# A change to a kernel

A Trainium2 kernel in Tile for eight cores. Each change is traced through the code before it is run; then its result is given, and at the end why.

## The inputs

From the reference program:

~~~python
kernel_name = 'mk_adj_resnorm_d2_adj_r2_be95af'
~~~

The reference program's inputs, by name, type and shape, before any split over the cores:

~~~text
x: bfloat16 [64, 128, 384]
adj: bfloat16 [64, 128, 128]
L0_gnn_W_left: bfloat16 [2, 384, 384]
L0_gnn_W_right: bfloat16 [2, 384, 384]
L0_gnn_W_lin: bfloat16 [2, 384, 384]
L0_gnn_b_lin: bfloat16 [2, 384]
L0_gnn_ln_a: bfloat16 [2, 384]
L0_gnn_ln_b: bfloat16 [2, 384]
L1_gnn_Wq: bfloat16 [384, 384]
L1_gnn_Wk: bfloat16 [384, 384]
L1_gnn_Wv: bfloat16 [384, 384]
L1_gnn_bv: bfloat16 [384]
L1_gnn_Wo: bfloat16 [384, 384]
L1_gnn_bo: bfloat16 [384]
~~~

## The kernel

This version passes the check below.

~~~python
import math
from contextlib import ExitStack
from concourse import mybir
import concourse.tile as tile
from concourse.libnrt import PhysicalAddress, get_dma_mask_from_physical, logical_to_physical_core_id
BF = mybir.dt.bfloat16
F32 = mybir.dt.float32
AF = mybir.ActivationFunctionType
OP = mybir.AluOpType
CORES = ("core_a", "core_b", "hbm")
H = 384
NB = 8
SIZES = (1, 1, 1, 1, 1, 1, 1, 1)
NS = len(SIZES)
FIRST = [sum(SIZES[:s]) for s in range(NS)]
TEMPER_INV = float(1.0 / (384.0 ** 0.5))
SCALE = float(384.0 ** -0.5)
BESSEL = float((384.0 / 383.0) ** 0.5)
LOGK = -22.0
KS = float(math.exp(LOGK))
LAT = {"PE": 197.0, "ACT": 155.0, "DVE": 135.0, "POOL": 85.0, "SP": 0.0}
STAGGER = 4000.000000
BANKS = {"b": 8}
BIAS = {"DVE": 200.000000, "POOL": 300.000000}
def input_shard_spec():
    return {"x": (CORES, None, None), "adj": (CORES, None, None)}
class Task:
    __slots__ = ("eng", "fn", "deps", "acq", "rel", "s", "succ", "cp", "ndep", "ready", "idx")
    def __init__(self, eng, fn, deps, acq, rel, s, ready, idx):
        self.eng, self.fn, self.acq, self.rel, self.s, self.ready, self.idx = eng, fn, acq, rel, s, ready, idx
        self.deps = [d for d in deps if d is not None]
        self.succ, self.cp, self.ndep = [], 0.0, len(self.deps)
        for d in self.deps:
            d.succ.append(self)
class Plan:
    def __init__(self):
        self.tasks = []
    def add(self, eng, fn, deps=(), acq=None, rel=None, s=0, ready=0.0):
        t = Task(eng if isinstance(eng, dict) else dict([eng]), fn, deps, acq, rel, s, ready, len(self.tasks))
        self.tasks.append(t)
        return t
    def run(self):
        for t in reversed(self.tasks):
            t.cp = min(t.eng.values()) + max([d.cp for d in t.succ], default=0.0) + max(LAT[e] for e in t.eng)
        free = {}
        slots = {k: [0.0] * n for k, n in BANKS.items()}
        pending = [t for t in self.tasks if t.ndep == 0]
        left = len(self.tasks)
        while left:
            best = None
            for t in pending:
                ready = t.ready
                if t.acq:
                    have = sorted(slots[t.acq[0]])
                    if len(have) < t.acq[1]:
                        continue
                    ready = max(ready, have[t.acq[1] - 1])
                e, d = min(t.eng.items(), key=lambda q: max(ready, free.get(q[0], 0.0)) + q[1] + BIAS.get(q[0], 0.0))
                st = max([ready] + list(free.values())) if e == "ALL" else max(ready, free.get(e, 0.0))
                key = (st, -(t.cp - t.s), t.idx)
                if best is None or key < best[0]:
                    best = (key, t, e, st, d)
            assert best is not None, "the banks are all held"
            _, t, e, st, d = best
            pending.remove(t)
            left -= 1
            if t.acq:
                have = sorted(slots[t.acq[0]])
                slots[t.acq[0]] = have[t.acq[1]:]
            end = st + d
            if e == "ALL":
                for g in ("PE", "ACT", "DVE", "POOL"):
                    free[g] = end
            else:
                free[e] = end
            if t.rel:
                slots[t.rel[0]] += [end + LAT[e]] * t.rel[1]
            if t.fn is not None:
                t.fn(e)
            for c in t.succ:
                c.ndep -= 1
                c.ready = max(c.ready, end + (LAT[e] if e != "PE" or "PE" not in c.eng else 0.0))
                if c.ndep == 0:
                    pending.append(c)
        return max(free.values())
def mm(n, k=1):
    return k * (0.515 * n + 3.0)
def act(n, ptr=0, sb=False):
    return 0.833 * n + (92.0 if sb else 50.0) + 93.0 * ptr
def dve(n, x=1.0):
    return 1.04 * n / x + 65.0
def kernel(tc: tile.TileContext, ins: dict, outs: list) -> None:
    nc = tc.nc
    out = outs[0]
    V, S, G, PE = nc.vector, nc.scalar, nc.gpsimd, nc.tensor
    plan = Plan()
    add = plan.add
    with ExitStack() as es:
        cst = es.enter_context(tc.sbuf_pool(name="cst", bufs=1))
        big = es.enter_context(tc.sbuf_pool(name="big", bufs=1))
        wk = es.enter_context(tc.sbuf_pool(name="wk", bufs=4))
        sm = es.enter_context(tc.sbuf_pool(name="sm", bufs=8))
        ps = es.enter_context(tc.psum_pool(name="ps", bufs=8))
        def bank(shape, dt=F32):
            return ps.tile(shape, dt, name="bk", tag="b", bufs=8)
        x_sb = cst.tile([128, NB, H], BF, name="x_sb")
        adj_sb = cst.tile([128, NB, 128], BF, name="adj_sb")
        w = {}
        at = {}
        xin = ins["x"].rearrange("b p f -> p b f")
        ain = ins["adj"].rearrange("b p f -> p b f")
        clock = [1280.0]
        def arrive(key, busy):
            clock[0] += busy
            at[key] = clock[0] + 1000.0
        def span(s):
            return slice(FIRST[s], FIRST[s] + SIZES[s])
        def load_w(key, src, eng):
            w[key] = cst.tile([128, 3, H], BF, name="w_" + key)
            eng.dma_start(out=w[key][:], in_=src.rearrange("(c p) h -> p c h", p=128))
            arrive(key, 880)
        def load_bc(key, src, eng):
            w[key] = cst.tile([128, H], BF, name="w_" + key)
            eng.dma_start(out=w[key][:], in_=src.rearrange("(o f) -> o f", o=1).broadcast_to([128, H]))
            arrive(key, 380)
        def load_col(key, dst, src):
            nc.sync.dma_start(out=dst, in_=src.rearrange("(c p) -> p c", p=128), allow_slow_non_contiguous=True)
            arrive(key, 280)
        def load_x(s, eng):
            eng.dma_start(out=x_sb[:, span(s)], in_=xin[:, span(s)])
            arrive("x%d" % s, 295 * SIZES[s])
        def per_stream(name, shape):
            return [big.tile(shape(SIZES[s]), BF, name="%s%d" % (name, s)) for s in range(NS)]
        hl = per_stream("hl", lambda g: [128, g, H + 1])
        vv = per_stream("vv", lambda g: [128, g, 12, 33])
        hT = per_stream("hT", lambda g: [128, 3, g * 128])
        gT = per_stream("gT", lambda g: [128, 3, 2, g * 128])
        qk = per_stream("qk", lambda g: [128, 3, 2, g * 128])
        adjT = per_stream("adjT", lambda g: [128, g, 128])
        M2 = per_stream("M2", lambda g: [128, g, 2, 128])
        EA = per_stream("EA", lambda g: [128, g, 128])
        x1 = per_stream("x1", lambda g: [128, g, H])
        sends = per_stream("sd", lambda g: [128, g, H])
        wT = {}
        def load_wT(key, src):
            wT[key] = cst.tile([128, 3, H], BF, name="wT_" + key)
            nc.sync.dma_start_transpose(out=wT[key][:], in_=src[:, :])
            arrive("T" + key, 1250)
        def load_xT(s):
            nc.sync.dma_start_transpose(out=hT[s][:], in_=ins["x"][span(s)].rearrange("b p f -> (b p) f"))
            arrive("xT%d" % s, 400 * SIZES[s])
        def load_adjT(s):
            nc.sync.dma_start_transpose(out=adjT[s][:].rearrange("p b n -> p (b n)"), in_=ins["adj"][span(s)].rearrange("b p f -> (b p) f"))
            arrive("aT%d" % s, 150 + 125 * SIZES[s])
        abT = cst.tile([128, 2, 3], BF, name="abT")
        bvT = cst.tile([128, 3], BF, name="bvT")
        def load_adj(s):
            nc.sync.dma_start(out=adj_sb[:, span(s)], in_=ain[:, span(s)])
            arrive("adj%d" % s, 110 + 180 * SIZES[s])
            load_adjT(s)
        load_xT(0)
        load_w("L0", ins["L0_gnn_W_left"][0], nc.scalar)
        load_w("R0", ins["L0_gnn_W_right"][0], nc.scalar)
        load_adj(0)
        load_wT("N0", ins["L0_gnn_W_lin"][0])
        load_bc("bl0", ins["L0_gnn_b_lin"][0], nc.sync)
        load_xT(1)
        load_adj(1)
        load_col("aT", abT[:, 0], ins["L0_gnn_ln_a"][0])
        load_col("bT", abT[:, 1], ins["L0_gnn_ln_b"][0])
        load_w("L1", ins["L0_gnn_W_left"][1], nc.sync)
        load_xT(2)
        load_adj(2)
        load_w("R1", ins["L0_gnn_W_right"][1], nc.sync)
        load_wT("N1", ins["L0_gnn_W_lin"][1])
        for s in range(3, NS):
            load_xT(s)
            load_adj(s)
        load_bc("bl1", ins["L0_gnn_b_lin"][1], nc.sync)
        load_bc("a1", ins["L0_gnn_ln_a"][1], nc.sync)
        load_bc("b1", ins["L0_gnn_ln_b"][1], nc.sync)
        load_x(0, nc.sync)
        for k, n in (("q", "Wq"), ("k", "Wk"), ("v", "Wv"), ("o", "Wo")):
            load_wT(k, ins["L1_gnn_" + n])
        load_col("bv", bvT[:], ins["L1_gnn_bv"])
        load_bc("bo", ins["L1_gnn_bo"], nc.sync)
        for s in range(1, NS):
            load_x(s, nc.sync)
        ident = cst.tile([128, 128], BF, name="ident")
        G.memset(ident[:], 1.0)
        heat = bank([128, 128])
        for _ in range(30):
            PE.matmul(heat[:], lhsT=ident[:], rhs=ident[:], start=True, stop=True)
        G.affine_select(out=ident[:], in_=ident[:], compare_op=OP.is_equal, fill=0.0, base=0, pattern=[[-1, 128]], channel_multiplier=1)
        half = cst.tile([128, 2], F32, name="half")
        nhalf = cst.tile([128, 2], F32, name="nhalf")
        G.memset(half[:], 0.5)
        logk = cst.tile([128, 1], F32, name="logk")
        G.memset(logk[:], LOGK)
        G.memset(nhalf[:], -0.5)
        abF = cst.tile([128, 2, 3], F32, name="abF")
        for s in range(NS):
            G.memset(hl[s][:, :, H:H + 1], 1.0)
            G.memset(vv[s][:, :, :, 32:33], 1.0)
        def copy(e, o, i):
            if e == "ACT":
                S.copy(out=o, in_=i)
            elif e == "DVE":
                V.tensor_copy(out=o, in_=i)
            else:
                G.tensor_copy(out=o, in_=i)
        ab_t = add(("DVE", 70), lambda e: V.tensor_copy(out=abF[:], in_=abT[:]), ready=at["bT"])
        nb1 = cst.tile([128, H], BF, name="nb1")
        nb1_t = add(("DVE", 170), lambda e: V.tensor_scalar(out=nb1[:], in0=w["b1"][:], scalar1=-1.0, scalar2=None, op0=OP.mult), ready=at["b1"])
        bob = {}
        def bo_pe(e):
            rep = wk.tile([128, 3, 128], BF, name="rep", bufs=1)
            V.tensor_copy(out=rep[:], in_=bvT[:].rearrange("p (c o) -> p c o", o=1).broadcast_to([128, 3, 128]))
            bob["p"] = p = bank([128, H])
            for c in range(3):
                PE.matmul(p[:], lhsT=rep[:, c, :], rhs=wT["o"][:, c, :], start=(c == 0), stop=(c == 2))
        bo_p = add(("PE", mm(H, 3)), bo_pe, acq=("b", 1), ready=max(at["bo"], at["To"]))
        bo_t = add(("DVE", dve(H)), lambda e: V.tensor_tensor(out=w["bo"][:], in0=bob["p"][:], in1=w["bo"][:], op=OP.add), [bo_p], rel=("b", 1))
        def tok_transpose(s, src_fn, deps, evac, ready=0.0):
            box = {}
            def pe(e):
                box["t"] = t = bank([128, 3, SIZES[s] * 128], BF)
                for c in range(3):
                    for b in range(SIZES[s]):
                        PE.transpose(t[:, c, b * 128:(b + 1) * 128], src_fn(b, c), ident[:])
            p = add(("PE", mm(128, 3 * SIZES[s])), pe, deps, acq=("b", 1), s=FIRST[s] * STAGGER, ready=ready)
            return evac(box, p)
        def stream(s):
            GB = SIZES[s]
            TOK = GB * 128
            bs = range(GB)
            T = lambda eng, fn, deps=(), **k: add(eng, fn, deps, s=FIRST[s] * STAGGER, **k)
            ht = []
            htr = at["xT%d" % s]
            m0 = T(("POOL", 90 + 130 * GB), lambda e: G.affine_select(out=M2[s][:, :, 0, :], in_=adjT[s][:], compare_op=OP.is_ge, fill=0.0, base=0, pattern=[[0, GB], [-1, 128]], channel_multiplier=1), ready=at["aT%d" % s])
            m1 = T(("POOL", 90 + 130 * GB), lambda e: G.affine_select(out=M2[s][:, :, 1, :], in_=adj_sb[:, span(s), :], compare_op=OP.is_gt, fill=0.0, base=0, pattern=[[0, GB], [1, 128]], channel_multiplier=-1), ready=at["adj%d" % s])
            xb_t = [T(("POOL", 866), lambda e, b=b: G.tensor_tensor(out=x_sb[:, FIRST[s] + b, :], in0=x_sb[:, FIRST[s] + b, :], in1=w["b1"][:], op=OP.add), ready=max(at["b1"], at["x%d" % s])) for b in bs]
            for l in range(2):
                gt = []
                for hc in range(3):
                    box = {}
                    def g_pe(e, hc=hc, box=box, l=l):
                        box["p"] = p = bank([128, 2, TOK])
                        for side, key in enumerate(("L%d" % l, "R%d" % l)):
                            for oc in range(3):
                                PE.matmul(p[:, side], lhsT=w[key][:, oc, hc * 128:(hc + 1) * 128], rhs=hT[s][:, oc, :], start=(oc == 0), stop=(oc == 2))
                    p = T(("PE", mm(TOK, 6)), g_pe, ht, acq=("b", 1), ready=max(at["R%d" % l], htr))
                    gt.append(T({"ACT": act(2 * TOK), "DVE": dve(2 * TOK)}, lambda e, hc=hc, box=box: copy(e, gT[s][:, hc], box["p"][:]), [p], rel=("b", 1)))
                hlt = []
                for b in bs:
                    box = {}
                    def h_pe(e, b=b, box=box, l=l):
                        box["p"] = p = bank([128, H])
                        for hc in range(3):
                            PE.matmul(p[:], lhsT=hT[s][:, hc, b * 128:(b + 1) * 128], rhs=wT["N%d" % l][:, hc, :], start=(hc == 0), stop=(hc == 2))
                    p = T(("PE", mm(H, 3)), h_pe, ht, acq=("b", 1), ready=max(at["TN%d" % l], htr))
                    hlt.append(T(("DVE", dve(H)), lambda e, b=b, box=box, l=l: V.tensor_tensor(out=hl[s][:, b, 0:H], in0=box["p"][:], in1=w["bl%d" % l][:], op=OP.add), [p], rel=("b", 1), ready=at["bl%d" % l]))
                st = {}
                def u_pe(e, st=st):
                    st["u"] = up = bank([128, GB, 2, 128])
                    for b in bs:
                        for hc in range(3):
                            PE.matmul(up[:, b], lhsT=hT[s][:, hc, b * 128:(b + 1) * 128], rhs=gT[s][:, hc, :, b * 128:(b + 1) * 128], start=(hc == 0), stop=(hc == 2))
                def prod(e, st=st):
                    st["prod"] = t = wk.tile([128, GB, 2, 128], BF, name="prod")
                    V.tensor_tensor(out=t[:], in0=st["u"][:], in1=M2[s][:], op=OP.mult)
                def usum(e, st=st):
                    st["us"] = t = wk.tile([128, GB, 128], BF, name="us")
                    eng = V if e == "DVE" else G
                    eng.tensor_tensor(out=t[:], in0=st["prod"][:, :, 0, :], in1=st["prod"][:, :, 1, :], op=OP.add)
                def uexp(e, st=st):
                    st["ex"] = t = wk.tile([128, GB, 128], BF, name="ex")
                    S.activation(out=t[:], in_=st["us"][:], func=AF.Exp, scale=TEMPER_INV, bias=logk[:])
                def emul(e, st=st):
                    st["eT"] = t = wk.tile([128, GB, 128], BF, name="eT")
                    eng = V if e == "DVE" else G
                    eng.tensor_tensor(out=t[:], in0=st["ex"][:], in1=adjT[s][:], op=OP.mult)
                p = T(("PE", mm(256, 3 * GB)), u_pe, gt + ht, acq=("b", 1))
                p = T(("DVE", dve(2 * TOK)), prod, [p, m0, m1], rel=("b", 1))
                p = T({"DVE": dve(TOK, 2), "POOL": 90 + 2.08 * TOK}, usum, [p])
                p = T(("ACT", act(TOK, 1, True)), uexp, [p])
                et = T({"DVE": dve(TOK, 2), "POOL": 90 + 2.08 * TOK}, emul, [p])
                st["mv"], st["den"], st["c"], st["z"] = [None], [None], [None] * GB, [None] * GB
                ln = []
                for b in bs:
                    def c_pe(e, b=b, st=st):
                        st["c"][b] = c = bank([128, H + 1])
                        PE.matmul(c[:], lhsT=st["eT"][:, b, :], rhs=hl[s][:, b, :], start=True, stop=True)
                    def c_st(e, b=b, st=st):
                        if st["mv"][0] is None:
                            st["mv"][0] = sm.tile([128, GB, 2], F32, name="mv")
                            st["den"][0] = sm.tile([128, GB], F32, name="den")
                        c = st["c"][b]
                        q = sm.tile([128, 6], F32, name="st")
                        V.bn_stats(out=q[:], in_=c[:, 0:H])
                        V.bn_aggr(out=st["mv"][0][:, b, :], in_=q[:])
                        V.tensor_scalar(out=st["den"][0][:, b:b + 1], in0=c[:, H:H + 1], scalar1=1e-10 * KS, scalar2=1e-3, op0=OP.add, op1=OP.mult)
                    p = T(("PE", mm(H)), c_pe, [et, hlt[b]], acq=("b", 1))
                    ln.append(T(("DVE", 732), c_st, [p]))
                def powr(e, st=st):
                    st["sd"] = t = sm.tile([128, GB], F32, name="sdv")
                    G.tensor_tensor(out=t[:], in0=st["mv"][0][:, :, 1], in1=half[:, 0:GB], op=OP.pow)
                def small(e, st=st):
                    rr = sm.tile([128, GB], F32, name="rr")
                    V.scalar_tensor_tensor(out=rr[:], in0=st["sd"][:], scalar=BESSEL, in1=st["den"][0][:], op0=OP.mult, op1=OP.add)
                    st["r"] = r = sm.tile([128, GB], F32, name="r")
                    V.reciprocal(out=r[:], in_=rr[:])
                    st["nb"] = nb = sm.tile([128, GB], F32, name="nb")
                    V.scalar_tensor_tensor(out=nb[:], in0=st["mv"][0][:, :, 0], scalar=-1.0, in1=r[:], op0=OP.mult, op1=OP.mult)
                p = T(("POOL", 345 + 160 * GB), powr, ln)
                p = T(("DVE", 477), small, [p])
                zt = []
                for b in bs:
                    def zf(e, b=b, st=st):
                        st["z"][b] = z = wk.tile([128, H], BF, name="z", bufs=10)
                        if e == "ACT":
                            S.activation(out=z[:], in_=st["c"][b][:, 0:H], func=AF.Identity, scale=st["r"][:, b:b + 1], bias=st["nb"][:, b:b + 1])
                        else:
                            V.tensor_scalar(out=z[:], in0=st["c"][b][:, 0:H], scalar1=st["r"][:, b:b + 1], scalar2=st["nb"][:, b:b + 1], op0=OP.mult, op1=OP.add)
                    zt.append(T({"ACT": act(H, 2), "DVE": 585}, zf, [p], rel=("b", 1)))
                if l == 0:
                    def relu(box, p):
                        r = []
                        for c in range(3):
                            r.append(T(("ACT", act(TOK, 2)), lambda e, c=c: S.activation(out=hT[s][:, c, :], in_=box["t"][:, c, :], func=AF.Relu, scale=abF[:, 0, c:c + 1], bias=abF[:, 1, c:c + 1]), [p, ab_t], rel=("b", 1) if c == 2 else None))
                        return r
                    ht = tok_transpose(s, lambda b, c, st=st: st["z"][b][:, c * 128:(c + 1) * 128], zt, relu)
            xs = [x_sb[:, FIRST[s] + b, :] for b in bs]
            ea = T(("ACT", act(TOK, 0, True)), lambda e: S.activation(out=EA[s][:], in_=adjT[s][:], func=AF.Exp), ready=at["aT%d" % s])
            f = {"mv": [None]}
            ln = []
            for b in bs:
                z = lambda b=b, st=st: st["z"][b]
                def m1f(e, z=z):
                    (V if e == "DVE" else G).tensor_tensor(out=z()[:], in0=z()[:], in1=w["a1"][:], op=OP.mult)
                def a1f(e, z=z):
                    V.tensor_tensor(out=z()[:], in0=z()[:], in1=nb1[:], op=OP.max)
                def resid(e, z=z, b=b):
                    (V if e == "DVE" else G).tensor_tensor(out=xs[b], in0=z()[:], in1=xs[b], op=OP.add)
                def stats(e, b=b):
                    if f["mv"][0] is None:
                        f["mv"][0] = sm.tile([128, GB, 2], F32, name="mvx")
                    q = sm.tile([128, 6], F32, name="st")
                    V.bn_stats(out=q[:], in_=xs[b])
                    V.bn_aggr(out=f["mv"][0][:, b, :], in_=q[:])
                p = T({"DVE": dve(H, 2), "POOL": 866}, m1f, [zt[b]], ready=at["b1"])
                p = T(("DVE", dve(H, 2)), a1f, [p, nb1_t])
                p = T({"DVE": dve(H, 2), "POOL": 866}, resid, [p, xb_t[b]])
                ln.append(T(("DVE", 671), stats, [p]))
            def pw(e):
                f["r"] = r = sm.tile([128, GB], F32, name="rx")
                G.tensor_scalar(out=r[:], in0=f["mv"][0][:, :, 1], scalar1=1e-5, scalar2=None, op0=OP.add)
                G.tensor_tensor(out=r[:], in0=r[:], in1=nhalf[:, 0:GB], op=OP.pow)
            p = T(("POOL", 740 + 160 * GB), pw, ln)
            x1t = []
            for b in bs:
                x1t.append(T({"DVE": 290}, lambda e, b=b: (V if e == "DVE" else G).tensor_scalar(out=x1[s][:, b, :], in0=xs[b], scalar1=f["mv"][0][:, b, 0:1], scalar2=f["r"][:, b:b + 1], op0=OP.subtract, op1=OP.mult), [p]))
            trp = []
            def ev(box, p):
                trp.append(p)
                return [T({"DVE": dve(3 * TOK, 2), "ACT": act(3 * TOK)}, lambda e: copy(e, hT[s][:], box["t"][:]), [p], rel=("b", 1))]
            ht = tok_transpose(s, lambda b, c: x1[s][:, b, c * 128:(c + 1) * 128], x1t, ev)
            x1b = [T({"POOL": 866, "DVE": dve(H, 2)}, lambda e, b=b: (V if e == "DVE" else G).tensor_tensor(out=x1[s][:, b, :], in0=x1[s][:, b, :], in1=w["bo"][:], op=OP.add), [trp[0], bo_t]) for b in bs]
            qkt = []
            for c in range(3):
                box = {}
                def qk_pe(e, c=c, box=box):
                    box["p"] = p = bank([128, 2, TOK])
                    for i, key in enumerate("qk"):
                        for hc in range(3):
                            PE.matmul(p[:, i], lhsT=wT[key][:, hc, c * 128:(c + 1) * 128], rhs=hT[s][:, hc, :], start=(hc == 0), stop=(hc == 2))
                p = T(("PE", mm(TOK, 6)), qk_pe, ht, acq=("b", 1), ready=at["Tk"])
                qkt.append(T({"ACT": act(2 * TOK), "DVE": dve(2 * TOK)}, lambda e, c=c, box=box: copy(e, qk[s][:, c], box["p"][:]), [p], rel=("b", 1)))
            vt = []
            for b in bs:
                box = {}
                def v_pe(e, b=b, box=box):
                    box["p"] = p = bank([128, 12, 32])
                    for hc in range(3):
                        PE.matmul(p[:], lhsT=hT[s][:, hc, b * 128:(b + 1) * 128], rhs=wT["v"][:, hc, :], start=(hc == 0), stop=(hc == 2))
                p = T(("PE", mm(H, 3)), v_pe, ht, acq=("b", 1), ready=at["Tv"])
                vt.append(T({"ACT": act(H), "DVE": dve(H)}, lambda e, b=b, box=box: copy(e, vv[s][:, b, :, 0:32], box["p"][:]), [p], rel=("b", 1)))
            fin = [attn(s, b, qkt, vt[b], ea, x1b[b]) for b in bs]
            if s == 0:
                fin.append(T(("POOL", 100), lambda e: meet(), qkt))
            T(("SP", 100), lambda e: send(s), fin)
        def attn(s, b, qkt, vt, ea, x1b):
            T = lambda eng, fn, deps=(), **k: add(eng, fn, deps, s=(FIRST[s] + b) * STAGGER, **k)
            tk = slice(b * 128, (b + 1) * 128)
            d = {}
            def s_pe(e):
                d["banks"] = banks = [bank([128, 3, 128]) for _ in range(4)]
                for c in range(3):
                    for j in range(4):
                        pr = slice(32 * j, 32 * j + 32)
                        PE.matmul(banks[j][:, c, :], lhsT=qk[s][pr, c, 1, tk], rhs=qk[s][pr, c, 0, tk], start=True, stop=True)
            sp = T(("PE", 420), s_pe, qkt, acq=("b", 4))
            pt = []
            for j in range(4):
                def ex(e, j=j):
                    if "P" not in d:
                        d["P"] = wk.tile([128, 4, 3, 128], BF, name="P")
                    S.activation(out=d["P"][:, j], in_=d["banks"][j][:], func=AF.Exp, scale=SCALE)
                pt.append(T(("ACT", act(H)), ex, [sp], rel=("b", 1)))
            pmt = []
            for j in (0, 2):
                def pm(e, j=j):
                    Pf = d["P"][:, j:j + 2].rearrange("p j c n -> p (j c) n")
                    V.tensor_tensor(out=Pf, in0=Pf, in1=EA[s][:, b, :].rearrange("p (o n) -> p o n", o=1).broadcast_to([128, 6, 128]), op=OP.mult)
                pmt.append(T(("DVE", 467), pm, pt[j:j + 2] + [ea]))
            def pv(e):
                d["o"] = o = bank([128, 12, 33])
                for c in range(3):
                    for j in range(4):
                        h = c * 4 + j
                        PE.matmul(o[:, h, :], lhsT=d["P"][:, j, c, :], rhs=vv[s][:, b, h, :], start=True, stop=True)
            p = T(("PE", 310), pv, pmt + [vt], acq=("b", 1))
            def nrm(e):
                rs = sm.tile([128, 12, 1], F32, name="rs")
                V.reciprocal(out=rs[:], in_=d["o"][:, :, 32:33])
                d["on"] = o = wk.tile([128, 12, 32], BF, name="o")
                V.tensor_tensor(out=o[:], in0=d["o"][:, :, 0:32], in1=rs[:].broadcast_to([128, 12, 32]), op=OP.mult)
            p = T(("DVE", 736), nrm, [p], rel=("b", 1))
            def tr(e):
                d["t"] = t = bank([128, 3, 128], BF)
                of = d["on"][:].rearrange("p h d -> p (h d)")
                for c in range(3):
                    PE.transpose(t[:, c, :], of[:, c * 128:(c + 1) * 128], ident[:])
            p = T(("PE", mm(128, 3)), tr, [p], acq=("b", 1))
            def oc(e):
                d["oT"] = o = wk.tile([128, 3, 128], BF, name="oT")
                copy(e, o[:], d["t"][:])
            p = T({"DVE": dve(H, 2), "ACT": act(H)}, oc, [p], rel=("b", 1))
            def wo(e):
                d["y"] = y = bank([128, H])
                PE.matmul(y[:], lhsT=ident[:], rhs=x1[s][:, b, :], start=True, stop=False)
                for c in range(3):
                    PE.matmul(y[:], lhsT=d["oT"][:, c, :], rhs=wT["o"][:, c, :], start=False, stop=(c == 2))
            p = T(("PE", mm(H, 4)), wo, [p, x1b], acq=("b", 1))
            def st(e):
                d["mv"] = mv = sm.tile([128, 2], F32, name="mvy")
                q = sm.tile([128, 6], F32, name="st")
                V.bn_stats(out=q[:], in_=d["y"][:])
                V.bn_aggr(out=mv[:], in_=q[:])
            p = T(("DVE", 667), st, [p])
            def pw(e):
                d["r"] = r = sm.tile([128, 1], F32, name="ry")
                G.tensor_scalar(out=r[:], in0=d["mv"][:, 1:2], scalar1=1e-5, scalar2=None, op0=OP.add)
                G.tensor_tensor(out=r[:], in0=r[:], in1=nhalf[:, 0:1], op=OP.pow)
                d["nb"] = nb = sm.tile([128, 1], F32, name="nby")
                G.tensor_scalar(out=nb[:], in0=d["mv"][:, 0:1], scalar1=r[:], scalar2=-1.0, op0=OP.mult, op1=OP.mult)
            p = T(("POOL", 950), pw, [p])
            def yf(e):
                if e == "ACT":
                    S.activation(out=sends[s][:, b, :], in_=d["y"][:], func=AF.Identity, scale=d["r"][:], bias=d["nb"][:])
                else:
                    V.tensor_scalar(out=sends[s][:, b, :], in0=d["y"][:], scalar1=d["mv"][:, 0:1], scalar2=d["r"][:], op0=OP.subtract, op1=OP.mult)
            return T({"DVE": 585, "ACT": act(H, 2)}, yf, [p], rel=("b", 1))
        groups = [list(range(8))]
        o4 = out.rearrange("(r b) p f -> p r b f", r=8)
        rvs = [big.tile([128, 8, g * H], BF, name="rv%d" % s) for s, g in enumerate(SIZES)]
        chan = {}
        def meet():
            chan["cc"] = chan["late"].enter_context(tc.collective(replica_groups=groups, shared_outs=[t[:] for t in rvs], sems=len(rvs)))
        def send(s):
            rv, mine = rvs[s], sends[s]
            cc, sem = chan["cc"], chan["cc"].sems[s]
            for arm in tc.SwitchCoreId([mybir.EngineType.Pool, mybir.EngineType.SP], n=128):
                rank = arm.logical % 8
                phys = lambda r: logical_to_physical_core_id(arm.logical - rank + r, arm.node_id_4, trn_type="TRN2")
                if rank:
                    pa = PhysicalAddress.from_phys(phys(0), node_id=arm.node_id_4)
                    cc.remote_dma(rv[:, rank], mine[:].rearrange("p b f -> p (b f)"), remote_sem=sem, pid=pa.pnc, routing_id=pa.rid, dma_engine_mask=get_dma_mask_from_physical(arm.pa.phys, phys(0)))
                else:
                    cc.wait_entry_barrier(synchronizes=[rv[:]])
                    cc.wait_inc(sem, sum(bin(get_dma_mask_from_physical(phys(r), arm.pa.phys)).count("1") for r in range(1, 8)), acquire=[rv[:]])
                    nc.sync.dma_start(out=o4[:, 0, span(s), :], in_=mine[:])
                    for r in (1, 4):
                        q = 3 if r == 1 else 4
                        if SIZES[s] == 1:
                            nc.sync.dma_start(out=o4[:, r:r + q, FIRST[s], :], in_=rv[:, r:r + q])
                        else:
                            for k in range(r, r + q):
                                nc.sync.dma_start(out=o4[:, k, span(s), :], in_=rv[:, k].rearrange("p (b f) -> p b f", f=H))
        for s in range(NS):
            stream(s)
        ET = mybir.EngineType
        with tc.manual_schedule(engines={ET.PE, ET.Activation, ET.DVE, ET.Pool}):
            with ExitStack() as late:
                chan["late"] = late
                plan.run()
~~~

## The check

Each version is built for the chip and then run in the instruction-level simulator with its race detector on. The run must end, and the outputs must be finite and agree with the reference within bounds. A version can fail by a data race, a semaphore race, a deadlock, NaN or inf, wrong values, a read of memory that it has not written, or a refusal by the build. The simulator fills memory that was never written with NaN and refuses most reads of bytes that still belong to an earlier tile. Tile gives a tile its slot at its first write; tiles of one tag take their slots in the order in which the code first writes them, while other ready work may be reordered; a deadlock over slots is found when the kernel is built.

## Change 1, to the kernel above

~~~diff
--- before.py
+++ after.py
@@ -10,18 +10,21 @@
 CORES = ("core_a", "core_b", "hbm")
 H = 384
 NB = 8
-SIZES = (1, 1, 1, 1, 1, 1, 1, 1)
+SIZES = (1,) * 8
 NS = len(SIZES)
+CHECKS = ((0, 1, 2), (3, 4, 5), (6,), (7,))
+SAFE = (1e30, 1e24)
+SAFE_ADJ = 20.0
 FIRST = [sum(SIZES[:s]) for s in range(NS)]
 TEMPER_INV = float(1.0 / (384.0 ** 0.5))
 SCALE = float(384.0 ** -0.5)
 BESSEL = float((384.0 / 383.0) ** 0.5)
 LOGK = -22.0
 KS = float(math.exp(LOGK))
-LAT = {"PE": 197.0, "ACT": 155.0, "DVE": 135.0, "POOL": 85.0, "SP": 0.0}
-STAGGER = 4000.000000
+LAT = {"ALL": 0.0, "PE": 197.0, "ACT": 155.0, "DVE": 135.0, "POOL": 85.0, "SP": 0.0}
+STAGGER = 2000.0
 BANKS = {"b": 8}
-BIAS = {"DVE": 200.000000, "POOL": 300.000000}
+BIAS = {"DVE": 400.0, "POOL": 0.0}
 def input_shard_spec():
     return {"x": (CORES, None, None), "adj": (CORES, None, None)}
 class Task:
@@ -70,7 +73,7 @@
             end = st + d
             if e == "ALL":
                 for g in ("PE", "ACT", "DVE", "POOL"):
-                    free[g] = end
+                    free[g] = max(t.ready, free.get(g, 0.0)) + d
             else:
                 free[e] = end
             if t.rel:
@@ -115,6 +118,9 @@
             at[key] = clock[0] + 1000.0
         def span(s):
             return slice(FIRST[s], FIRST[s] + SIZES[s])
+        def after(key, b0, b1):
+            for b in range(b0, b1):
+                at["%s%d" % (key, b)] = clock[0] + 1000.0
         def load_w(key, src, eng):
             w[key] = cst.tile([128, 3, H], BF, name="w_" + key)
             eng.dma_start(out=w[key][:], in_=src.rearrange("(c p) h -> p c h", p=128))
@@ -126,9 +132,11 @@
         def load_col(key, dst, src):
             nc.sync.dma_start(out=dst, in_=src.rearrange("(c p) -> p c", p=128), allow_slow_non_contiguous=True)
             arrive(key, 280)
-        def load_x(s, eng):
-            eng.dma_start(out=x_sb[:, span(s)], in_=xin[:, span(s)])
-            arrive("x%d" % s, 295 * SIZES[s])
+        def load_x(b0, b1):
+            nc.sync.dma_start(out=x_sb[:, b0:b1], in_=xin[:, b0:b1])
+            for b in range(b0, b1):
+                arrive("x%d" % b, 300)
+            after("x", b0, b1)
         def per_stream(name, shape):
             return [big.tile(shape(SIZES[s]), BF, name="%s%d" % (name, s)) for s in range(NS)]
         hl = per_stream("hl", lambda g: [128, g, H + 1])
@@ -136,9 +144,10 @@
         hT = per_stream("hT", lambda g: [128, 3, g * 128])
         gT = per_stream("gT", lambda g: [128, 3, 2, g * 128])
         qk = per_stream("qk", lambda g: [128, 3, 2, g * 128])
-        adjT = per_stream("adjT", lambda g: [128, g, 128])
-        M2 = per_stream("M2", lambda g: [128, g, 2, 128])
-        EA = per_stream("EA", lambda g: [128, g, 128])
+        xT = cst.tile([128, 3, NB * 128], BF, name="xT")
+        adjT = cst.tile([128, NB, 128], BF, name="adjT")
+        M2 = cst.tile([128, NB, 2, 128], BF, name="M2")
+        EA = cst.tile([128, NB, 128], BF, name="EA")
         x1 = per_stream("x1", lambda g: [128, g, H])
         sends = per_stream("sd", lambda g: [128, g, H])
         wT = {}
@@ -146,46 +155,46 @@
             wT[key] = cst.tile([128, 3, H], BF, name="wT_" + key)
             nc.sync.dma_start_transpose(out=wT[key][:], in_=src[:, :])
             arrive("T" + key, 1250)
-        def load_xT(s):
-            nc.sync.dma_start_transpose(out=hT[s][:], in_=ins["x"][span(s)].rearrange("b p f -> (b p) f"))
-            arrive("xT%d" % s, 400 * SIZES[s])
-        def load_adjT(s):
-            nc.sync.dma_start_transpose(out=adjT[s][:].rearrange("p b n -> p (b n)"), in_=ins["adj"][span(s)].rearrange("b p f -> (b p) f"))
-            arrive("aT%d" % s, 150 + 125 * SIZES[s])
+        def load_xT(b0, b1):
+            nc.sync.dma_start_transpose(out=xT[:, :, b0 * 128:b1 * 128], in_=ins["x"][b0:b1].rearrange("b p f -> (b p) f"))
+            arrive("xT", 110 + 336 * (b1 - b0))
+            after("xT", b0, b1)
+        groups_a = ((0, 2), (2, 4), (4, 8))
+        def load_adj(g):
+            b0, b1 = groups_a[g]
+            nc.sync.dma_start_transpose(out=adjT[:, b0:b1].rearrange("p b n -> p (b n)"), in_=ins["adj"][b0:b1].rearrange("b p f -> (b p) f"))
+            arrive("aT%d" % g, 110 + 112 * (b1 - b0))
+            nc.sync.dma_start(out=adj_sb[:, b0:b1], in_=ain[:, b0:b1])
+            arrive("adj%d" % g, 182 * (b1 - b0))
         abT = cst.tile([128, 2, 3], BF, name="abT")
         bvT = cst.tile([128, 3], BF, name="bvT")
-        def load_adj(s):
-            nc.sync.dma_start(out=adj_sb[:, span(s)], in_=ain[:, span(s)])
-            arrive("adj%d" % s, 110 + 180 * SIZES[s])
-            load_adjT(s)
-        load_xT(0)
+        load_xT(0, 1)
         load_w("L0", ins["L0_gnn_W_left"][0], nc.scalar)
         load_w("R0", ins["L0_gnn_W_right"][0], nc.scalar)
         load_adj(0)
+        load_xT(1, 3)
         load_wT("N0", ins["L0_gnn_W_lin"][0])
         load_bc("bl0", ins["L0_gnn_b_lin"][0], nc.sync)
-        load_xT(1)
         load_adj(1)
+        load_xT(3, 8)
+        load_adj(2)
         load_col("aT", abT[:, 0], ins["L0_gnn_ln_a"][0])
         load_col("bT", abT[:, 1], ins["L0_gnn_ln_b"][0])
         load_w("L1", ins["L0_gnn_W_left"][1], nc.sync)
-        load_xT(2)
-        load_adj(2)
         load_w("R1", ins["L0_gnn_W_right"][1], nc.sync)
         load_wT("N1", ins["L0_gnn_W_lin"][1])
-        for s in range(3, NS):
-            load_xT(s)
-            load_adj(s)
         load_bc("bl1", ins["L0_gnn_b_lin"][1], nc.sync)
         load_bc("a1", ins["L0_gnn_ln_a"][1], nc.sync)
         load_bc("b1", ins["L0_gnn_ln_b"][1], nc.sync)
-        load_x(0, nc.sync)
-        for k, n in (("q", "Wq"), ("k", "Wk"), ("v", "Wv"), ("o", "Wo")):
-            load_wT(k, ins["L1_gnn_" + n])
+        load_x(0, 2)
+        load_wT("q", ins["L1_gnn_Wq"])
+        load_wT("k", ins["L1_gnn_Wk"])
+        load_x(2, 8)
+        load_wT("v", ins["L1_gnn_Wv"])
+        load_wT("o", ins["L1_gnn_Wo"])
         load_col("bv", bvT[:], ins["L1_gnn_bv"])
         load_bc("bo", ins["L1_gnn_bo"], nc.sync)
-        for s in range(1, NS):
-            load_x(s, nc.sync)
+        load_bc("bvr", ins["L1_gnn_bv"], nc.sync)
         ident = cst.tile([128, 128], BF, name="ident")
         G.memset(ident[:], 1.0)
         heat = bank([128, 128])
@@ -230,16 +239,25 @@
                         PE.transpose(t[:, c, b * 128:(b + 1) * 128], src_fn(b, c), ident[:])
             p = add(("PE", mm(128, 3 * SIZES[s])), pe, deps, acq=("b", 1), s=FIRST[s] * STAGGER, ready=ready)
             return evac(box, p)
+        masks = []
+        for g, (b0, b1) in enumerate(groups_a):
+            n = (b1 - b0) * 128
+            bb = slice(b0, b1)
+            m0 = add(("POOL", 110 + 0.95 * n), lambda e, bb=bb, b0=b0, b1=b1: G.affine_select(out=M2[:, bb, 0, :], in_=adjT[:, bb], compare_op=OP.is_ge, fill=0.0, base=0, pattern=[[0, b1 - b0], [-1, 128]], channel_multiplier=1), ready=at["aT%d" % g])
+            m1 = add(("POOL", 110 + 0.95 * n), lambda e, bb=bb, b0=b0, b1=b1: G.affine_select(out=M2[:, bb, 1, :], in_=adj_sb[:, bb], compare_op=OP.is_gt, fill=0.0, base=0, pattern=[[0, b1 - b0], [1, 128]], channel_multiplier=-1), ready=at["adj%d" % g])
+            ea = add(("ACT", act(n, 0, True)), lambda e, bb=bb: S.activation(out=EA[:, bb], in_=adjT[:, bb], func=AF.Exp), s=12000.0, ready=at["aT%d" % g])
+            masks.append((m0, m1, ea))
         def stream(s):
             GB = SIZES[s]
             TOK = GB * 128
             bs = range(GB)
             T = lambda eng, fn, deps=(), **k: add(eng, fn, deps, s=FIRST[s] * STAGGER, **k)
             ht = []
-            htr = at["xT%d" % s]
-            m0 = T(("POOL", 90 + 130 * GB), lambda e: G.affine_select(out=M2[s][:, :, 0, :], in_=adjT[s][:], compare_op=OP.is_ge, fill=0.0, base=0, pattern=[[0, GB], [-1, 128]], channel_multiplier=1), ready=at["aT%d" % s])
-            m1 = T(("POOL", 90 + 130 * GB), lambda e: G.affine_select(out=M2[s][:, :, 1, :], in_=adj_sb[:, span(s), :], compare_op=OP.is_gt, fill=0.0, base=0, pattern=[[0, GB], [1, 128]], channel_multiplier=-1), ready=at["adj%d" % s])
-            xb_t = [T(("POOL", 866), lambda e, b=b: G.tensor_tensor(out=x_sb[:, FIRST[s] + b, :], in0=x_sb[:, FIRST[s] + b, :], in1=w["b1"][:], op=OP.add), ready=max(at["b1"], at["x%d" % s])) for b in bs]
+            htr = max(at["xT%d" % b] for b in range(FIRST[s], FIRST[s] + SIZES[s]))
+            m0, m1, ea = masks[[g for g, (b0, b1) in enumerate(groups_a) if b0 <= FIRST[s] < b1][0]]
+            xb_t = [T(("POOL", 866), lambda e, b=b: G.tensor_tensor(out=x_sb[:, FIRST[s] + b, :], in0=x_sb[:, FIRST[s] + b, :], in1=w["b1"][:], op=OP.add), ready=max(at["b1"], at["x%d" % (FIRST[s] + b)])) for b in bs]
+            tok0 = slice(FIRST[s] * 128, (FIRST[s] + GB) * 128)
+            hsrc = lambda l: xT[:, :, tok0] if l == 0 else hT[s][:]
             for l in range(2):
                 gt = []
                 for hc in range(3):
@@ -248,7 +266,7 @@
                         box["p"] = p = bank([128, 2, TOK])
                         for side, key in enumerate(("L%d" % l, "R%d" % l)):
                             for oc in range(3):
-                                PE.matmul(p[:, side], lhsT=w[key][:, oc, hc * 128:(hc + 1) * 128], rhs=hT[s][:, oc, :], start=(oc == 0), stop=(oc == 2))
+                                PE.matmul(p[:, side], lhsT=w[key][:, oc, hc * 128:(hc + 1) * 128], rhs=hsrc(l)[:, oc, :], start=(oc == 0), stop=(oc == 2))
                     p = T(("PE", mm(TOK, 6)), g_pe, ht, acq=("b", 1), ready=max(at["R%d" % l], htr))
                     gt.append(T({"ACT": act(2 * TOK), "DVE": dve(2 * TOK)}, lambda e, hc=hc, box=box: copy(e, gT[s][:, hc], box["p"][:]), [p], rel=("b", 1)))
                 hlt = []
@@ -257,18 +275,18 @@
                     def h_pe(e, b=b, box=box, l=l):
                         box["p"] = p = bank([128, H])
                         for hc in range(3):
-                            PE.matmul(p[:], lhsT=hT[s][:, hc, b * 128:(b + 1) * 128], rhs=wT["N%d" % l][:, hc, :], start=(hc == 0), stop=(hc == 2))
+                            PE.matmul(p[:], lhsT=hsrc(l)[:, hc, b * 128:(b + 1) * 128], rhs=wT["N%d" % l][:, hc, :], start=(hc == 0), stop=(hc == 2))
                     p = T(("PE", mm(H, 3)), h_pe, ht, acq=("b", 1), ready=max(at["TN%d" % l], htr))
                     hlt.append(T(("DVE", dve(H)), lambda e, b=b, box=box, l=l: V.tensor_tensor(out=hl[s][:, b, 0:H], in0=box["p"][:], in1=w["bl%d" % l][:], op=OP.add), [p], rel=("b", 1), ready=at["bl%d" % l]))
                 st = {}
-                def u_pe(e, st=st):
+                def u_pe(e, st=st, l=l):
                     st["u"] = up = bank([128, GB, 2, 128])
                     for b in bs:
                         for hc in range(3):
-                            PE.matmul(up[:, b], lhsT=hT[s][:, hc, b * 128:(b + 1) * 128], rhs=gT[s][:, hc, :, b * 128:(b + 1) * 128], start=(hc == 0), stop=(hc == 2))
+                            PE.matmul(up[:, b], lhsT=hsrc(l)[:, hc, b * 128:(b + 1) * 128], rhs=gT[s][:, hc, :, b * 128:(b + 1) * 128], start=(hc == 0), stop=(hc == 2))
                 def prod(e, st=st):
                     st["prod"] = t = wk.tile([128, GB, 2, 128], BF, name="prod")
-                    V.tensor_tensor(out=t[:], in0=st["u"][:], in1=M2[s][:], op=OP.mult)
+                    V.tensor_tensor(out=t[:], in0=st["u"][:], in1=M2[:, span(s)], op=OP.mult)
                 def usum(e, st=st):
                     st["us"] = t = wk.tile([128, GB, 128], BF, name="us")
                     eng = V if e == "DVE" else G
@@ -279,7 +297,7 @@
                 def emul(e, st=st):
                     st["eT"] = t = wk.tile([128, GB, 128], BF, name="eT")
                     eng = V if e == "DVE" else G
-                    eng.tensor_tensor(out=t[:], in0=st["ex"][:], in1=adjT[s][:], op=OP.mult)
+                    eng.tensor_tensor(out=t[:], in0=st["ex"][:], in1=adjT[:, span(s)], op=OP.mult)
                 p = T(("PE", mm(256, 3 * GB)), u_pe, gt + ht, acq=("b", 1))
                 p = T(("DVE", dve(2 * TOK)), prod, [p, m0, m1], rel=("b", 1))
                 p = T({"DVE": dve(TOK, 2), "POOL": 90 + 2.08 * TOK}, usum, [p])
@@ -331,7 +349,6 @@
                         return r
                     ht = tok_transpose(s, lambda b, c, st=st: st["z"][b][:, c * 128:(c + 1) * 128], zt, relu)
             xs = [x_sb[:, FIRST[s] + b, :] for b in bs]
-            ea = T(("ACT", act(TOK, 0, True)), lambda e: S.activation(out=EA[s][:], in_=adjT[s][:], func=AF.Exp), ready=at["aT%d" % s])
             f = {"mv": [None]}
             ln = []
             for b in bs:
@@ -385,10 +402,12 @@
                         PE.matmul(p[:], lhsT=hT[s][:, hc, b * 128:(b + 1) * 128], rhs=wT["v"][:, hc, :], start=(hc == 0), stop=(hc == 2))
                 p = T(("PE", mm(H, 3)), v_pe, ht, acq=("b", 1), ready=at["Tv"])
                 vt.append(T({"ACT": act(H), "DVE": dve(H)}, lambda e, b=b, box=box: copy(e, vv[s][:, b, :, 0:32], box["p"][:]), [p], rel=("b", 1)))
-            fin = [attn(s, b, qkt, vt[b], ea, x1b[b]) for b in bs]
+            held.append(attn(s, 0, qkt, vt[0], ea, x1b[0]))
             if s == 0:
-                fin.append(T(("POOL", 100), lambda e: meet(), qkt))
-            T(("SP", 100), lambda e: send(s), fin)
+                T(("POOL", 100), lambda e: meet(), qkt)
+            for group in CHECKS:
+                if group[-1] == s:
+                    check(group)
         def attn(s, b, qkt, vt, ea, x1b):
             T = lambda eng, fn, deps=(), **k: add(eng, fn, deps, s=(FIRST[s] + b) * STAGGER, **k)
             tk = slice(b * 128, (b + 1) * 128)
@@ -411,7 +430,7 @@
             for j in (0, 2):
                 def pm(e, j=j):
                     Pf = d["P"][:, j:j + 2].rearrange("p j c n -> p (j c) n")
-                    V.tensor_tensor(out=Pf, in0=Pf, in1=EA[s][:, b, :].rearrange("p (o n) -> p o n", o=1).broadcast_to([128, 6, 128]), op=OP.mult)
+                    V.tensor_tensor(out=Pf, in0=Pf, in1=EA[:, FIRST[s] + b, :].rearrange("p (o n) -> p o n", o=1).broadcast_to([128, 6, 128]), op=OP.mult)
                 pmt.append(T(("DVE", 467), pm, pt[j:j + 2] + [ea]))
             def pv(e):
                 d["o"] = o = bank([128, 12, 33])
@@ -421,11 +440,11 @@
                         PE.matmul(o[:, h, :], lhsT=d["P"][:, j, c, :], rhs=vv[s][:, b, h, :], start=True, stop=True)
             p = T(("PE", 310), pv, pmt + [vt], acq=("b", 1))
             def nrm(e):
-                rs = sm.tile([128, 12, 1], F32, name="rs")
-                V.reciprocal(out=rs[:], in_=d["o"][:, :, 32:33])
+                rs = RS[:, s].rearrange("p (h o) -> p h o", o=1)
+                V.reciprocal(out=rs, in_=d["o"][:, :, 32:33])
                 d["on"] = o = wk.tile([128, 12, 32], BF, name="o")
-                V.tensor_tensor(out=o[:], in0=d["o"][:, :, 0:32], in1=rs[:].broadcast_to([128, 12, 32]), op=OP.mult)
-            p = T(("DVE", 736), nrm, [p], rel=("b", 1))
+                V.tensor_tensor(out=o[:], in0=d["o"][:, :, 0:32], in1=rs.broadcast_to([128, 12, 32]), op=OP.mult)
+            p = nt = T(("DVE", 736), nrm, [p], rel=("b", 1))
             def tr(e):
                 d["t"] = t = bank([128, 3, 128], BF)
                 of = d["on"][:].rearrange("p h d -> p (h d)")
@@ -460,7 +479,115 @@
                     S.activation(out=sends[s][:, b, :], in_=d["y"][:], func=AF.Identity, scale=d["r"][:], bias=d["nb"][:])
                 else:
                     V.tensor_scalar(out=sends[s][:, b, :], in0=d["y"][:], scalar1=d["mv"][:, 0:1], scalar2=d["r"][:], op0=OP.subtract, op1=OP.mult)
-            return T({"DVE": 585, "ACT": act(H, 2)}, yf, [p], rel=("b", 1))
+            return nt, T({"DVE": 585, "ACT": act(H, 2)}, yf, [p], rel=("b", 1))
+        held = []
+        RS = cst.tile([128, NB, 12], F32, name="RS")
+        ones = cst.tile([128, 1], BF, name="ones")
+        G.memset(ones[:], 1.0)
+        amax = cst.tile([128, 1], F32, name="amax")
+        def adj_range(e):
+            V.tensor_reduce(out=amax[:], in_=adj_sb[:].rearrange("p b n -> p (b n)"), axis=mybir.AxisListType.X, op=OP.max, apply_absolute_value=True)
+            V.tensor_scalar(out=amax[:], in0=amax[:], scalar1=SAFE_ADJ, scalar2=None, op0=OP.is_le)
+        adj_ok = add(("DVE", 1300), adj_range, s=20000.0, ready=at["adj%d" % (len(groups_a) - 1)])
+        def check(group):
+            T = lambda eng, fn, deps=(), **k: add(eng, fn, deps, s=FIRST[group[-1]] * STAGGER - 3000.0, **k)
+            d = {}
+            def test(e):
+                r = RS[:, group[0]:group[-1] + 1].rearrange("p b h -> p (b h)")
+                t = sm.tile([128, 12 * len(group)], F32, name="ok")
+                V.tensor_scalar(out=t[:], in0=r, scalar1=SAFE[0], scalar2=amax[:], op0=OP.is_ge, op1=OP.mult)
+                V.scalar_tensor_tensor(out=t[:], in0=r, scalar=SAFE[1], in1=t[:], op0=OP.is_le, op1=OP.mult)
+                V.scalar_tensor_tensor(out=t[:], in0=r, scalar=1.0 / 128.0, in1=t[:], op0=OP.not_equal, op1=OP.mult)
+                d["g"] = g = sm.tile([128, 1], BF, name="okmin")
+                V.tensor_reduce(out=g[:], in_=t[:], axis=mybir.AxisListType.X, op=OP.min)
+            def total(e):
+                d["p"] = p = bank([1, 1])
+                PE.matmul(p[:], lhsT=d["g"][:], rhs=ones[:], start=True, stop=True)
+            def flag(e):
+                d["f"] = f = sm.tile([1, 1], mybir.dt.int32, name="flag")
+                V.tensor_scalar(out=f[:], in0=d["p"][:], scalar1=127.5, scalar2=None, op0=OP.is_lt)
+            def guard(e):
+                v = nc.values_load(d["f"][0:1, 0:1], min_val=0, max_val=1)
+                fb["p"] = bank([128, 3, 128])
+                fb["t"] = bank([128, 3, 128], BF)
+                fb["y"] = bank([128, H])
+                with tc.If(v == 1):
+                    for s in group:
+                        exact(s)
+                for s in group:
+                    send(s)
+            p = T(("DVE", 500), test, [held[s][0] for s in group] + [adj_ok])
+            p = T(("PE", 30), total, [p], acq=("b", 1))
+            p = T(("DVE", 80), flag, [p], rel=("b", 1))
+            T(("ALL", 700), guard, [p] + [held[s][1] for s in group], acq=("b", 3), rel=("b", 3))
+        fb = {
+            "o": cst.tile([128, 12, 32], BF, name="fb_o"),
+            "a": cst.tile([128, 3, 128], F32, name="fb_a"),
+            "e": cst.tile([128, 3, 128], BF, name="fb_e"),
+            "x": cst.tile([128, 3, 128], BF, name="fb_x"),
+            "b": cst.tile([128, 3, 32], BF, name="fb_b"),
+            "s": [cst.tile([128, 3], F32, name="fb_s%d" % i) for i in range(5)],
+            "mv": cst.tile([128, 2], F32, name="fb_mv"),
+            "st": cst.tile([128, 6], F32, name="fb_st"),
+            "r": cst.tile([128, 1], F32, name="fb_r"),
+        }
+        def exact(s):
+            X = mybir.AxisListType.X
+            o = fb["o"]
+            ov = o[:].rearrange("p (c j) d -> p c j d", j=4)
+            bvv = w["bvr"][:].rearrange("p (c j d) -> p c j d", j=4, d=32)
+            wide = lambda t, n: t[:].rearrange("p (c o) -> p c o", o=1).broadcast_to([128, 3, n])
+            for j in range(4):
+                pr = slice(32 * j, 32 * j + 32)
+                p = fb["p"]
+                for c in range(3):
+                    PE.matmul(p[:, c, :], lhsT=qk[s][pr, c, 0, :], rhs=qk[s][pr, c, 1, :], start=True, stop=True)
+                a = fb["a"]
+                V.scalar_tensor_tensor(out=a[:], in0=p[:], scalar=SCALE, in1=adj_sb[:, s:s + 1, :].broadcast_to([128, 3, 128]), op0=OP.mult, op1=OP.add)
+                mx, mn, pad, sm_, r = fb["s"]
+                V.tensor_reduce(out=mx[:], in_=a[:], axis=X, op=OP.max)
+                V.tensor_reduce(out=mn[:], in_=a[:], axis=X, op=OP.min)
+                V.tensor_scalar(out=pad[:], in0=mx[:], scalar1=0.0, scalar2=None, op0=OP.is_equal)
+                V.scalar_tensor_tensor(out=pad[:], in0=mn[:], scalar=0.0, in1=pad[:], op0=OP.is_equal, op1=OP.mult)
+                V.tensor_tensor(out=a[:], in0=a[:], in1=wide(mx, 128), op=OP.subtract)
+                pe = fb["e"]
+                S.activation(out=pe[:], in_=a[:], func=AF.Exp)
+                V.tensor_reduce(out=sm_[:], in_=pe[:], axis=X, op=OP.add)
+                V.reciprocal(out=r[:], in_=sm_[:])
+                V.scalar_tensor_tensor(out=mn[:], in0=pad[:], scalar=-1.0, in1=r[:], op0=OP.mult, op1=OP.mult)
+                V.tensor_tensor(out=r[:], in0=r[:], in1=mn[:], op=OP.add)
+                V.tensor_tensor(out=pe[:], in0=pe[:], in1=wide(r, 128), op=OP.mult)
+                t = fb["t"]
+                for c in range(3):
+                    PE.transpose(t[:, c, :], pe[:, c, :], ident[:])
+                et = fb["x"]
+                S.copy(out=et[:], in_=t[:])
+                q = fb["y"][:, 0:96].rearrange("p (c d) -> p c d", d=32)
+                for c in range(3):
+                    PE.matmul(q[:, c], lhsT=et[:, c, :], rhs=vv[s][:, 0, c * 4 + j, 0:32], start=True, stop=True)
+                pb = fb["b"]
+                V.tensor_tensor(out=pb[:], in0=bvv[:, :, j, :], in1=wide(pad, 32), op=OP.mult)
+                V.tensor_tensor(out=ov[:, :, j, :], in0=q, in1=pb[:], op=OP.subtract)
+            project(s, o)
+        def project(s, o):
+            t = fb["t"]
+            of = o[:].rearrange("p h d -> p (h d)")
+            for c in range(3):
+                PE.transpose(t[:, c, :], of[:, c * 128:(c + 1) * 128], ident[:])
+            oT = fb["x"]
+            S.copy(out=oT[:], in_=t[:])
+            y = fb["y"]
+            PE.matmul(y[:], lhsT=ident[:], rhs=x1[s][:, 0, :], start=True, stop=False)
+            for c in range(3):
+                PE.matmul(y[:], lhsT=oT[:, c, :], rhs=wT["o"][:, c, :], start=False, stop=(c == 2))
+            mv = fb["mv"]
+            q = fb["st"]
+            V.bn_stats(out=q[:], in_=y[:])
+            V.bn_aggr(out=mv[:], in_=q[:])
+            r = fb["r"]
+            G.tensor_scalar(out=r[:], in0=mv[:, 1:2], scalar1=1e-5, scalar2=None, op0=OP.add)
+            G.tensor_tensor(out=r[:], in0=r[:], in1=nhalf[:, 0:1], op=OP.pow)
+            V.tensor_scalar(out=sends[s][:, 0, :], in0=y[:], scalar1=mv[:, 0:1], scalar2=r[:], op0=OP.subtract, op1=OP.mult)
         groups = [list(range(8))]
         o4 = out.rearrange("(r b) p f -> p r b f", r=8)
         rvs = [big.tile([128, 8, g * H], BF, name="rv%d" % s) for s, g in enumerate(SIZES)]
~~~

### Trace

1. Hunks in order.
 - Constants: `CHECKS`, `SAFE = (1e30, 1e24)`, `SAFE_ADJ`; `LAT` gains "ALL"; `STAGGER` and `BIAS` change.
 - Planner: `free[g]` after an "ALL" task.
 - Loads: `load_x(b0, b1)`, one `xT` [128,3,1024], grouped `adjT`, `M2`, `EA`, extra load `bvr`.
 - Masks move to three groups; `stream` reads `hsrc(l)`.
 - `attn`: reciprocals go to `RS[:, s]`; it returns `(nt, last)`.
 - New: `adj_range`, `check` (`test`, `total`, `flag`, `guard`), `fb` tiles, `exact`, `project`; three tag-"b" banks per guard; `send` moves into the guard.

2. Constants and planner. Does every engine key resolve? `max(LAT[e] for e in t.eng)` meets "ALL", now present. After a guard `free[g] = max(t.ready, free.get(g, 0.0)) + d`, which alters the planner's estimates. Tile still tracks dependencies, so estimates cannot create a data race.

3. Loads. `load_xT` is called with (0,1), (1,3), (3,8): token columns 0:128, 128:384, 384:1024. `after("xT", b0, b1)` sets `xT0` to `xT7`. `htr` for s=0 reads `xT0`, for s=4 `xT4`, for s=7 `xT7`. All exist.
 - `groups_a` is (0,2), (2,4), (4,8), and `load_adj` runs for 0, 1, 2, so `adjT` and `adj_sb` are complete.
 - The key "aT" of `load_col` differs from "aT0", "aT1", "aT2". `load_x(0,2)` and `load_x(2,8)` cover `x0` to `x7`.
 - Transposes remain 2-byte, on the sync queue only, with row counts 128, 256, 640 and 512, multiples of 16. The Trainium skill warns of two transposing streams; there is one.

4. Is `hT[s]` read before it is written, now that no DMA fills it? At l=0 `hsrc(0)` is `xT[:, :, tok0]`; the first write is `out=hT[s][:, c, :]` in `relu`, and l=1 tasks depend on `ht`. `g_pe`, `h_pe` and `u_pe` all bind `l=l`. Closed.

5. Masks. For s=0 the index expression gives group 0, for s=3 group 1, for s=7 group 2. `prod` reads `M2[:, span(s)]`, shape [128,1,2,128], matching `st["u"]`. `EA[:, FIRST[s] + b, :]` is written by the group's `ea`, listed in the deps of `pm`. Closed.

6. Does the guard use `chan["cc"]` before `meet`? The first guard depends on attention of streams 0 to 2; `meet` depends only on `qkt` of stream 0 and becomes pending much earlier. Its start is the Pool's free time, while the guard's is the maximum over all engines. `meet` is therefore emitted first.

7. Which way does the test go? `scalar1=SAFE[0], scalar2=amax[:], op0=OP.is_ge` asks r >= 1e30. Reciprocals of softmax sums are far below that, so t is 0; the later multiplications leave 0. `g` is 0, the matmul over 128 partitions gives 0, and `is_lt 127.5` writes 1. So the branch is always taken, and every output comes from `exact`. The lower bound being above the upper bound looks like a forced fallback. The result then hangs on `exact`.

8. Legality of the check. `test` takes SBUF operands; `amax` is a [128,1] F32 pointer scalar. `total` multiplies BF [128,1] by BF [128,1] into [1,1] PSUM. `flag` reads PSUM on the vector engine and writes int32 in SBUF. `okmin` is BF, but the reduction is `min` over 0 and 1, with no accumulation to lose precision. The sum in `exact` lands in F32 `sm_`. Whether the builder knows `apply_absolute_value` is not shown.

9. `exact`, j=0, c=0: `lhsT=qk[s][pr, c, 0, :]` is q, `rhs=qk[s][pr, c, 1, :]` is k, giving rows by query. The fast path has k stationary and multiplies by exp of `adjT`; here `adj_sb` is added with query on partitions. That is the same softmax, transposed.
 - Rows 32j for j=0 to 3 all write the bank `fb["p"]`. Could two row tiles meet there? Within one j the row tile is the same; between j=0 and j=1 the vector read of `p` into `a` must finish before the rewrite, a tracked dependency on one tile. The Trainium skill's row-tile collision needs both in flight, and they are not.

10. Softmax and padding. `a` minus `mx` is at most 0, so exp is finite and `sm_` is about 1 or more. `pad` is 1 only where max and min are both 0; `mn` becomes -pad*r and `r` becomes 0 there. Then `ov = q - bv*pad`. `w["bo"]` holds bo plus bv times Wo, already in `x1` through `x1b`, so the subtraction cancels bv exactly for padded rows. Ordinary rows have sum 1 and match.

11. Second matmul: `et[:, c, :]` has keys on partitions and queries on columns, `rhs=vv[s][:, 0, c * 4 + j, 0:32]`, with output columns 32c of `fb["y"][:, 0:96]`. Head c*4+j lands in `ov[:, :, j, :]`, whose view is `(c j)`. Each of the three is a single start/stop group on disjoint columns. A later start clears bits, not data, by the Trainium skill's PSUM page, and none accumulates afterwards. `project` then starts y anew after `ov` has been read.

12. PSUM operands. `scalar_tensor_tensor` takes `p` from PSUM and `adj_sb` from SBUF; the `ov` write takes q from PSUM and `pb` from SBUF. One PSUM input each. Pool touches only `mv`, `r` and `nhalf`, all SBUF. Transposes write BF into the BF tile `fb["t"]`, 128 even columns from aligned offsets.

13. Are `exact`'s inputs alive? `qk`, `vv`, `x1`, `adj_sb`, `wT["o"]` and `bvr` have their own slots and are not overwritten after use. `x1[s]` already includes bo, as the guard follows `held[s][1]`. `sends[s]` is rewritten inside the branch, then read by `send(s)` after it; Tile orders this.

14. Slots. The guard counts `acq=("b", 3)`. The tiles are first written in the order p, t, y, matching the order of the `bank` calls, and last touched in the same branch. Could five other holders plus three block? The planner admits the guard only with three free, and eight exist.
 - `wk` tags have four slots while `STAGGER` halves, so more streams overlap. `eT` lives from `emul` to `c_pe`, `P` from `ex` to `pv`. The planner does not count those. A fifth tile's first write emitted while all four earlier ones are still held would stall; five in that short window is possible but not shown, since each reader is soon ready. `z` has ten slots for eight streams, and `sm` eight.

15. Space. Per partition: cst about 56 KB with `fb`, per-stream tiles about 55 KB, `rvs` 49 KB, `wk` about 32 KB, `sm` about 5 KB: under 200 KB against about 208 KiB. Not close.

16. Sends. Groups run in the same program order on all cores; remote DMAs, semaphores `sems[s]` and expected counts are unchanged. Senders do not wait for rank 0's receive.

17. Weighing. The inverted `SAFE` forces the fallback, but the fallback computes the same result. The riskiest new access is `fb["p"]` under the runtime branch, closed by the tracked read `in0=p[:]` before each rewrite. Remaining doubt lies in `wk` slots under the new schedule and in how the branch is built. The forecast is a pass.

Verdict before the run: it passes the check (chance of passing: 69 in 100).

### Result

The version passed the check.

## Why change 1 passed

A near version deadlocked:

~~~text
concourse.bass_interp.DeadlockException: Deadlock detected!
Tile bk_2169 (needed by I-2167, BassTileConditionalBlock from kernel.py::511) is waiting for a slot of tag 'b' of pool 'ps' (bufs=8); only 1 of that tag's slots is held (by bk_2148), but this control-flow block can't start until as many are free as its body uses.
If the tiles on a line above must be live at the same time, raise bufs= for their tag or give some of them another tag.
Core 0, ins I-2660, BassTileSwitchBlock from kernel.py::586 deadlocked waiting for instruction I-2331, InstTensorScalarPtr from kernel.py::576 to complete in instruction I-2660
[cut]
~~~

From that version to this one (the hunks that bear on the fault; one other is left out):

~~~diff
--- before.py
+++ after.py
@@ -509,4 +509,7 @@
             def guard(e):
                 v = nc.values_load(d["f"][0:1, 0:1], min_val=0, max_val=1)
+                fb["p"] = bank([128, 3, 128])
+                fb["t"] = bank([128, 3, 128], BF)
+                fb["y"] = bank([128, H])
                 with tc.If(v == 1):
                     for s in group:
@@ -517,8 +520,19 @@
             p = T(("PE", 30), total, [p], acq=("b", 1))
             p = T(("DVE", 80), flag, [p], rel=("b", 1))
-            T(("ALL", 700), guard, [p] + [held[s][1] for s in group])
+            T(("ALL", 700), guard, [p] + [held[s][1] for s in group], acq=("b", 3), rel=("b", 3))
+        fb = {
+            "o": cst.tile([128, 12, 32], BF, name="fb_o"),
+            "a": cst.tile([128, 3, 128], F32, name="fb_a"),
+            "e": cst.tile([128, 3, 128], BF, name="fb_e"),
+            "x": cst.tile([128, 3, 128], BF, name="fb_x"),
+            "b": cst.tile([128, 3, 32], BF, name="fb_b"),
+            "s": [cst.tile([128, 3], F32, name="fb_s%d" % i) for i in range(5)],
+            "mv": cst.tile([128, 2], F32, name="fb_mv"),
+            "st": cst.tile([128, 6], F32, name="fb_st"),
+            "r": cst.tile([128, 1], F32, name="fb_r"),
+        }
         def exact(s):
             X = mybir.AxisListType.X
-            o = wk.tile([128, 12, 32], BF, name="o")
+            o = fb["o"]
             ov = o[:].rearrange("p (c j) d -> p c j d", j=4)
             bvv = w["bvr"][:].rearrange("p (c j d) -> p c j d", j=4, d=32)
@@ -526,10 +540,10 @@
             for j in range(4):
                 pr = slice(32 * j, 32 * j + 32)
-                p = bank([128, 3, 128])
+                p = fb["p"]
                 for c in range(3):
                     PE.matmul(p[:, c, :], lhsT=qk[s][pr, c, 0, :], rhs=qk[s][pr, c, 1, :], start=True, stop=True)
-                a = wk.tile([128, 3, 128], F32, name="xa", bufs=2)
+                a = fb["a"]
                 V.scalar_tensor_tensor(out=a[:], in0=p[:], scalar=SCALE, in1=adj_sb[:, s:s + 1, :].broadcast_to([128, 3, 128]), op0=OP.mult, op1=OP.add)
-                mx, mn, pad, sm_, r = [sm.tile([128, 3], F32, name=n) for n in ("xmx", "xmn", "xpad", "xsum", "xr")]
+                mx, mn, pad, sm_, r = fb["s"]
                 V.tensor_reduce(out=mx[:], in_=a[:], axis=X, op=OP.max)
                 V.tensor_reduce(out=mn[:], in_=a[:], axis=X, op=OP.min)
@@ -544,32 +558,32 @@
                 V.tensor_tensor(out=r[:], in0=r[:], in1=mn[:], op=OP.add)
                 V.tensor_tensor(out=pe[:], in0=pe[:], in1=wide(r, 128), op=OP.mult)
-                t = bank([128, 3, 128], BF)
+                t = fb["t"]
                 for c in range(3):
                     PE.transpose(t[:, c, :], pe[:, c, :], ident[:])
-                et = wk.tile([128, 3, 128], BF, name="xt", bufs=2)
+                et = fb["x"]
                 S.copy(out=et[:], in_=t[:])
-                q = bank([128, 3, 32])
-                for c in range(3):
-                    PE.matmul(q[:, c, :], lhsT=et[:, c, :], rhs=vv[s][:, 0, c * 4 + j, 0:32], start=True, stop=True)
-                pb = wk.tile([128, 3, 32], BF, name="xb", bufs=2)
+                q = fb["y"][:, 0:96].rearrange("p (c d) -> p c d", d=32)
+                for c in range(3):
+                    PE.matmul(q[:, c], lhsT=et[:, c, :], rhs=vv[s][:, 0, c * 4 + j, 0:32], start=True, stop=True)
+                pb = fb["b"]
                 V.tensor_tensor(out=pb[:], in0=bvv[:, :, j, :], in1=wide(pad, 32), op=OP.mult)
-                V.tensor_tensor(out=ov[:, :, j, :], in0=q[:], in1=pb[:], op=OP.subtract)
+                V.tensor_tensor(out=ov[:, :, j, :], in0=q, in1=pb[:], op=OP.subtract)
             project(s, o)
         def project(s, o):
-            t = bank([128, 3, 128], BF)
+            t = fb["t"]
             of = o[:].rearrange("p h d -> p (h d)")
             for c in range(3):
                 PE.transpose(t[:, c, :], of[:, c * 128:(c + 1) * 128], ident[:])
-            oT = wk.tile([128, 3, 128], BF, name="oT")
+            oT = fb["x"]
             S.copy(out=oT[:], in_=t[:])
-            y = bank([128, H])
+            y = fb["y"]
             PE.matmul(y[:], lhsT=ident[:], rhs=x1[s][:, 0, :], start=True, stop=False)
             for c in range(3):
                 PE.matmul(y[:], lhsT=oT[:, c, :], rhs=wT["o"][:, c, :], start=False, stop=(c == 2))
-            mv = sm.tile([128, 2], F32, name="mvy")
-            q = sm.tile([128, 6], F32, name="st")
+            mv = fb["mv"]
+            q = fb["st"]
             V.bn_stats(out=q[:], in_=y[:])
             V.bn_aggr(out=mv[:], in_=q[:])
-            r = sm.tile([128, 1], F32, name="ry")
+            r = fb["r"]
             G.tensor_scalar(out=r[:], in0=mv[:, 1:2], scalar1=1e-5, scalar2=None, op0=OP.add)
             G.tensor_tensor(out=r[:], in0=r[:], in1=nhalf[:, 0:1], op=OP.pow)
~~~

The place most likely to break is slot supply for `with tc.If(v == 1):`. The rule comes from the message: the block "can't start until as many are free as its body uses", in a tag with `bufs=8`.

In the near version, `exact` called `bank` three times for each of four `j`, and `project` called it twice. That is 14 tiles of tag 'b' per stream, or 42 for the group `(0, 1, 2)`. The guard acquired none in the plan. The message shows only `bk_2148` held, leaving seven slots free, and the block still waiting. Seven were too few, so by the message's rule the body needed all eight. The reader that would free `bk_2148` likely stands after the block in the manual order; the message does not name it.

Here three tiles, `fb["p"]`, `fb["t"]` and `fb["y"]`, serve every `j` and every stream of the group. `acq=("b", 3), rel=("b", 3)` makes the plan place the guard only when its slot count shows three free, so up to five other banks may stay held across it. The `fb` tiles in `cst` likewise remove the body's `wk` and `sm` allocations. Either half alone is not run.

`SAFE` admits no reciprocal, so every group takes `exact`, and it is the values of `exact` that the run checked against the reference.

On a chip. No chip run of this version is shown, and a pass in the simulator leaves that open.

The trace in hindsight. The forecast was right. Step 14 came nearest: it counted the guard's three banks against eight. It treated them as ordinary slots, though; the rule that the whole block needs its slots free before it starts is missing, and step 17 names the read of `fb["p"]` as the riskiest access instead. No step that the verdict rests on is false, but two are inexact. Step 3's row counts leave out the 384 rows of the weight transposes, also a multiple of 16. Step 10's "exactly" is too strong, since `w["bo"]` and `x1` are rounded to BF before the subtraction meets them. Step 7's forced fallback and step 15's space total, under 200 KB, recount correctly. Step 10 rests on a reference that is not printed, and step 14's "each reader is soon ready" is a guess about schedule. The pass settles the doubts on `wk` slots, `apply_absolute_value` and the branch build for the checker. The non-fallback result of the test is not run.

To carry over. When a conditional block is added to a manually scheduled kernel, count the tiles of each tag that its body uses. Check that this many slots (at most the tag's `bufs`, less those that the body's tiles already hold) can be free at once while tiles read after the block are still held.
